# A change to a kernel

A Trainium2 kernel in Tile for eight cores. Each change is traced through the code before it is run; then its result is given, and at the end why.

## The inputs

From the reference program:

~~~python
kernel_name = 'mk_seq_preln_d1_jaxref_r8_9f2772'
_drawn_inputs = setup_float32
def setup_float32(seed: int=0):
    np.random.seed(seed)
    _w = jnp.asarray
    def _L0_attn_setup():
        import jax, jax.numpy as jnp
        import numpy as np
        NUM_HEADS = 1
        LN_EPS = 1e-05
        key = jax.random.key(0)
        ks = jax.random.split(key, 4)
        B, L, D = (8, 512, 128)
        x = jax.random.normal(ks[0], (B, L, D), dtype=jnp.float32)
        qkv_w = jax.random.normal(ks[1], (3 * D, D), dtype=jnp.float32) * np.float32(np.sqrt(1.0 / D))
        qkv_b = jnp.zeros((3 * D,), dtype=jnp.float32)
        proj_w = jax.random.normal(ks[2], (D, D), dtype=jnp.float32) * np.float32(np.sqrt(1.0 / D))
        proj_b = jnp.zeros((D,), dtype=jnp.float32)
        return {'x': x, 'norm_w': jnp.ones((D,), dtype=jnp.float32), 'norm_b': jnp.zeros((D,), dtype=jnp.float32), 'qkv_w': qkv_w, 'qkv_b': qkv_b, 'proj_w': proj_w, 'proj_b': proj_b}
    _L0_attn_in = _L0_attn_setup()
    def _L0_ffn_setup():
        import jax, jax.numpy as jnp
        import numpy as np
        E, D, F = (8, 128, 512)
        B, S = (4, 256)
        def _layernorm(x, g, b, eps=1e-05):
            mu = jnp.mean(x, axis=-1, keepdims=True)
            var = jnp.var(x, axis=-1, keepdims=True)
            return (x - mu) * jax.lax.rsqrt(var + eps) * g + b
        key = jax.random.key(0)
        ks = jax.random.split(key, 5)
        return {'input_features': jax.random.normal(ks[0], (B, S, D), jnp.float32), 'centroids': jax.random.normal(ks[1], (E, D), jnp.float32) * 0.1, 'ln_g': jnp.ones((E, D), jnp.float32), 'ln_b': jnp.zeros((E, D), jnp.float32), 'w1': jax.random.normal(ks[2], (E, F, D), jnp.float32) * (1.0 / np.sqrt(D).astype(np.float32)), 'b1': jnp.zeros((E, F), jnp.float32), 'w2': jax.random.normal(ks[3], (E, D, F), jnp.float32) * (1.0 / np.sqrt(F).astype(np.float32)), 'b2': jnp.zeros((E, D), jnp.float32)}
    _L0_ffn_in = _L0_ffn_setup()
    _d = {'L0_attn_x': _L0_attn_in['x'], 'L0_attn_norm_w': _L0_attn_in['norm_w'], 'L0_attn_norm_b': _L0_attn_in['norm_b'], 'L0_attn_qkv_w': _L0_attn_in['qkv_w'], 'L0_attn_qkv_b': _L0_attn_in['qkv_b'], 'L0_attn_proj_w': _L0_attn_in['proj_w'], 'L0_attn_proj_b': _L0_attn_in['proj_b'], 'L0_ffn_centroids': _L0_ffn_in['centroids'], 'L0_ffn_ln_g': _L0_ffn_in['ln_g'], 'L0_ffn_ln_b': _L0_ffn_in['ln_b'], 'L0_ffn_w1': _L0_ffn_in['w1'], 'L0_ffn_b1': _L0_ffn_in['b1'], 'L0_ffn_w2': _L0_ffn_in['w2'], 'L0_ffn_b2': _L0_ffn_in['b2']}
    _x0 = _d['L0_attn_x']
    _d['L0_attn_x'] = jax.random.normal(jax.random.fold_in(jax.random.key(0), 1), (16, 256, 128), dtype=_x0.dtype)
    del _x0
    return _d
def setup_float32(seed=0):
    import zlib
    import numpy as np
    out = dict(_drawn_inputs(seed))
    spreads = {'L0_attn_norm_w': (1.0, 0.2),
     'L0_attn_norm_b': (0.0, 0.1),
     'L0_attn_qkv_b': (0.0, 0.1),
     'L0_attn_proj_b': (0.0, 0.1),
     'L0_ffn_ln_g': (1.0, 0.2),
     'L0_ffn_ln_b': (0.0, 0.41),
     'L0_ffn_b1': (0.0, 0.422),
     'L0_ffn_b2': (0.0, 0.305)}
    factors = {}
    for name, (base, spread) in spreads.items():
        noise = np.random.default_rng([zlib.crc32(name.encode()), seed]).standard_normal(out[name].shape)
        drawn = base * np.exp(spread * noise) if base else spread * noise
        out[name] = jnp.asarray(drawn.astype(out[name].dtype))
    for name, factor in factors.items():
        out[name] = (out[name] * factor).astype(out[name].dtype)
    return out
def setup_inputs():
    return {k: jnp.asarray(v).astype(jnp.bfloat16) for k, v in setup_float32(0).items()}
~~~

## The kernel

This version passes the check below.

~~~python
import math
import concourse.bass as bass
from concourse import mybir
from concourse.libnrt import PhysicalAddress
from concourse.replica_groups import get_dma_mask_from_physical, logical_to_physical_core_id
FP32 = mybir.dt.float32
BF16 = mybir.dt.bfloat16
FP16 = mybir.dt.float16
I16 = mybir.dt.int16
I32 = mybir.dt.int32
ACTF = mybir.ActivationFunctionType
ALU = mybir.AluOpType
AX = mybir.AxisListType
EPS = 1e-5
CAP = 64
ALLAX = ("core_a", "core_b", "hbm")
def input_shard_spec():
    return {
        "L0_attn_x": (ALLAX, None, None),
        "L0_ffn_ln_g": (ALLAX, None),
        "L0_ffn_ln_b": (ALLAX, None),
        "L0_ffn_w1": (ALLAX, None, None),
        "L0_ffn_b1": (ALLAX, None),
        "L0_ffn_w2": (ALLAX, None, None),
    }
def bf16(v):
    m, e = math.frexp(v)
    return math.ldexp(round(m * 256), e - 8)
def kernel(tc, ins, outs):
    nc = tc.nc
    out = outs[0]
    groups = [list(range(8))]
    x = ins["L0_attn_x"]
    ET = mybir.EngineType
    with (
        tc.sbuf_pool(name="sb", bufs=1) as sb,
        tc.psum_pool(name="ps", bufs=7) as ps,
        tc.psum_pool(name="psd", bufs=1) as psd,
        tc.manual_schedule(engines={ET.PE, ET.Activation, ET.DVE, ET.Pool}),
    ):
        def T(shape, dt, name):
            return sb.tile(shape, dt, name=name)
        def PS(dt=FP32):
            n = 512 if dt == FP32 else 1024
            return ps.tile([128, n], dt, name="ps", tag="ps")
        mm = nc.tensor.matmul
        tr = nc.tensor.transpose
        V, A, G = nc.vector, nc.scalar, nc.gpsimd
        xb = T([128, 4, 128], BF16, "xb")
        nc.sync.dma_start(
            out=xb[:].rearrange("p (n j) d -> p n j d", j=2),
            in_=x[:, :, :].rearrange("n (p j) d -> p n j d", j=2),
        )
        A.preload_act_table_set("natural_log_exp_and_others")
        wqkv = T([128, 3, 128], BF16, "wqkv")
        A.dma_start(out=wqkv[:], in_=ins["L0_attn_qkv_w"][:, :].rearrange("(c p) d -> p c d", p=128))
        def zeros(eng, t):
            eng.memset(t.bitcast(FP32), 0.0)
        def col(name, src, eng):
            t = T([128, 1], BF16, name)
            eng.dma_start(out=t[:], in_=src.rearrange("(p o) -> p o", o=1))
            return t
        def row0(name, src, n, eng):
            t = T([128, n], BF16, name)
            zeros(V, t[:])
            eng.dma_start(out=t[0:1, :], in_=src)
            return t
        nwc = col("nwc", ins["L0_attn_norm_w"][:], nc.sync)
        w1s = T([128, 4, 128], BF16, "w1s")
        A.dma_start(out=w1s[:], in_=ins["L0_ffn_w1"][0, :, :].rearrange("(p c) d -> p c d", c=4))
        nbc = col("nbc", ins["L0_attn_norm_b"][:], nc.sync)
        bqp = row0("bqp", ins["L0_attn_qkv_b"][:].rearrange("(o f) -> o f", o=1), 384, nc.sync)
        b1p = row0("b1p", ins["L0_ffn_b1"][:, :], 512, nc.sync)
        c8 = T([128, 128], BF16, "c8")
        zeros(V, c8[:])
        nc.sync.dma_start(out=c8[0:8, :], in_=ins["L0_ffn_centroids"][:, :])
        wp = T([128, 128], BF16, "wp")
        nc.sync.dma_start(out=wp[:], in_=ins["L0_attn_proj_w"][:, :])
        pbc = col("pbc", ins["L0_attn_proj_b"][:], nc.sync)
        w2s = T([128, 512], BF16, "w2s")
        nc.sync.dma_start(out=w2s[:], in_=ins["L0_ffn_w2"][0, :, :])
        b2q = T([128, 4, 128], BF16, "b2q")
        zeros(V, b2q[:])
        for i in range(4):
            nc.sync.dma_start(out=b2q[8 * i:8 * i + 8, i, :], in_=ins["L0_ffn_b2"][:, :])
        pid = nc.sync.partition_id()
        b2p = T([128, 1024], BF16, "b2p")
        ohT = T([128, 128], BF16, "ohT")
        ohs = T([128, 128], BF16, "ohs")
        ident = T([128, 128], BF16, "ident")
        zeros(G, ident[:])
        G.affine_select(out=ident[:], in_=ident[:], compare_op=ALU.not_equal, fill=1.0, base=0,
                        pattern=[[-1, 128]], channel_multiplier=1)
        idm = T([128, 128], FP16, "idm")
        zeros(G, idm[:])
        G.affine_select(out=idm[:], in_=idm[:], compare_op=ALU.not_equal, fill=1.0, base=-1,
                        pattern=[[-1, 128]], channel_multiplier=1)
        G.memset(idm[0:1, 0:127], -1.0)
        gc = col("gc", ins["L0_ffn_ln_g"][0, :], nc.gpsimd)
        lbc = col("lbc", ins["L0_ffn_ln_b"][0, :], nc.gpsimd)
        ones = T([128, 128], BF16, "ones")
        V.memset(ones[:], 1.0)
        e0 = T([128, 128], BF16, "e0")
        zeros(V, e0[:])
        V.memset(e0[0:1, :], 1.0)
        e127 = T([128, 128], BF16, "e127")
        zeros(V, e127[:])
        V.memset(e127[0:1, 127:128], 1.0)
        z = T([128, 4, 130], FP16, "z")
        V.memset(z[:, :, 128:129], 1.0)
        z2 = T([128, 4, 130], BF16, "z2")
        EPS2 = EPS * EPS / (1.0 + EPS)
        eps1 = T([128, 1], FP32, "eps1")
        V.memset(eps1[:], EPS)
        eps2 = T([128, 1], FP32, "eps2")
        V.memset(eps2[:], EPS2)
        epc = T([128, 1], BF16, "epc")
        root = (128 * EPS2) ** 0.5
        hi = bf16(root)
        V.memset(epc[:], 0.0)
        V.memset(epc[0:1, :], hi)
        V.memset(epc[32:33, :], bf16(root - hi))
        ex = T([128, 4, 1], FP32, "ex")
        V.memset(ex[:], -0.5)
        exh = T([128, 4, 1], FP32, "exh")
        V.memset(exh[:], 0.5)
        bpt = T([128, 128], FP16, "bpt")
        zeros(V, bpt[:])
        icm = T([128, 137], FP16, "icm")
        V.memset(icm[:, 136:137], 1.0 / 128)
        id16 = T([128, 128], FP16, "id16")
        utri = T([128, 128], BF16, "utri")
        off = T([128, 32], BF16, "off")
        iop = T([128, 4], FP32, "iop")
        iot = T([128, 8 * CAP], I16, "iot")
        res = [T([128, 4, 256], BF16, f"res{k}") for k in range(4)]
        scr = psd.tile([128, 512], FP32, name="scr", tag="scr")
        def keep_busy(k):
            for _ in range(k):
                mm(scr[:, 0:128], ident[:], ident[:], start=True, stop=True)
        def power(out, in0, eps, exponent, name, eng=G):
            t = T(list(in0.shape), FP32, name)
            eng.tensor_scalar(out=t[:], in0=in0, scalar1=eps, scalar2=None, op0=ALU.add)
            G.tensor_tensor(out=out, in0=t[:], in1=exponent, op=ALU.pow)
        keep_busy(20)
        st = T([128, 4, 6], FP32, "st")
        mv = T([128, 4, 2], FP32, "mv")
        s12 = T([128, 4, 1], FP32, "s12")
        r12 = T([128, 4, 1], FP32, "r12")
        r1 = T([128, 4, 1], FP32, "r1")
        nwf = T([128, 2], FP32, "nwf")
        ba = T([128, 128], FP16, "ba")
        be = T([128, 128], BF16, "be")
        rho = T([128, 4, 1], FP32, "rho")
        def half(n):
            return slice(2 * n, 2 * n + 2)
        def norm(i):
            V.tensor_scalar(out=z[:, i, 0:128], in0=xb[:, i, :], scalar1=mv[:, i, 0:1],
                            scalar2=r12[:, i, :], op0=ALU.subtract, op1=ALU.mult)
        def stats(i):
            V.bn_stats(out=st[:, i, :], in_=xb[:, i, :])
        def aggr(i):
            V.bn_aggr(out=mv[:, i, :], in_=st[:, i, :])
        lv = T([128, 4, 1], FP32, "lv")
        lw = T([128, 4, 1], FP32, "lw")
        def root(out, in_, t, bias, exponent):
            A.activation(out=t, in_=in_, func=ACTF.Ln, bias=bias)
            A.activation(out=out, in_=t, func=ACTF.Exp, scale=exponent)
        def rstd(n):
            root(r12[:, half(n), :], mv[:, half(n), 1:2], lv[:, half(n), :], eps2[:], -0.5)
        stats(0)
        stats(1)
        aggr(0)
        aggr(1)
        rstd(0)
        stats(2)
        stats(3)
        aggr(2)
        aggr(3)
        G.tensor_copy(out=nwf[:, 0:1], in_=nwc[:])
        V.tensor_scalar(out=ba[:, 0:127], in0=idm[:, 0:127], scalar1=nwf[:, 0:1], scalar2=None, op0=ALU.mult)
        G.tensor_copy(out=ba[:, 127:128], in_=nbc[:])
        norm(0)
        norm(1)
        G.tensor_copy(out=nwf[:, 1:2], in_=gc[:])
        G.tensor_copy(out=be[:, 127:128], in_=lbc[:])
        G.tensor_scalar(out=be[:, 0:127], in0=idm[:, 0:127], scalar1=nwf[:, 1:2], scalar2=None, op0=ALU.mult)
        G.iota(iot[:], pattern=[[1, 8 * CAP]], base=0, channel_multiplier=0)
        pt = PS(BF16)
        for c in range(3):
            tr(pt[:, c * 128:(c + 1) * 128], wqkv[:, c, :], ident[:])
        wT = T([128, 384], FP16, "wT")
        A.copy(out=wT[:, 0:256], in_=pt[:, 0:256])
        rstd(1)
        A.copy(out=wT[:, 256:384], in_=pt[:, 256:384])
        V.tensor_copy(out=id16[:], in_=ident[:])
        norm(2)
        norm(3)
        V.tensor_scalar(out=icm[:, 0:128], in0=id16[:], scalar1=-1.0 / 128, scalar2=None, op0=ALU.add)
        keep_busy(3)
        w1T = T([128, 512], BF16, "w1T")
        pq = PS()
        mm(pq[:, 0:256], e127[:], bqp[:, 0:256], start=True, stop=False)
        mm(pq[:, 0:256], ba[:], wT[:, 0:256], start=False, stop=True)
        wqk = T([128, 256], FP16, "wqk")
        wv = T([128, 128], FP16, "wv")
        g = T([128, 2, 128], FP16, "g")
        t1 = T([128, 2, 128], FP16, "t1")
        nmx = T([128, 2], FP32, "nmx")
        pr = T([128, 2, 128], FP16, "pr")
        sm = T([128, 2], FP32, "sm")
        wsend = T([128, 2, 512], BF16, "wsend")
        dg = T([128, 4, 128], FP16, "dg")
        zT = T([128, 512], FP16, "zT")
        wpa = T([128, 138], FP16, "wpa")
        cb = T([128, 8], FP16, "cb")
        pg = [PS(), PS()]
        def gram(n):
            for j in range(2):
                zi = z[:, 2 * n + j, 1:129]
                mm(pg[n][:, 0:128], zi, zi, start=j == 0, stop=j == 1)
        def score(n):
            mm(pg[n][:, 256:384], wqk[:, 0:128], t1[:, n, :], start=True, stop=True)
        def neg_max(n):
            V.tensor_reduce(out=nmx[:, n:n + 1], in_=pg[n][:, 256:384], axis=AX.X, op=ALU.max, negate=True)
        def expo(n):
            A.activation(out=pr[:, n, :], in_=pg[n][:, 256:384], func=ACTF.Exp,
                         bias=nmx[:, n:n + 1], scale=1.0, accum_out=sm[:, n:n + 1])
        wall = [T([128, 8, 512], BF16, f"wall{k}") for k in range(2)]
        weights = tc.collective(replica_groups=groups, shared_outs=[w[:] for w in wall], sems=2)
        cw = weights.__enter__()
        incs = []
        def send_weights(k):
            incs.append(cw.remote_dma_broadcast_einops(wall[k][:], wsend[:, k, :], remote_sem=cw.sems[k],
                                                       repeat="R p f -> S p R f"))
        A.copy(out=wqk[:], in_=pq[:, 0:256])
        gram(0)
        pt1 = [PS(BF16), PS(BF16)]
        for c in range(4):
            tr(pt1[c // 2][:, c % 2 * 128:(c % 2 + 1) * 128], w1s[:, c, :], ident[:])
        A.activation(out=g[:, 0, :], in_=pg[0][:, 0:128], func=ACTF.Copy, scale=1.0 / 16)
        A.copy(out=w1T[:, 0:256], in_=pt1[0][:, 0:256])
        A.activation(out=lw[:], in_=mv[:, :, 1:2], func=ACTF.Ln, bias=eps1[:])
        pc = PS()
        mm(pc[:, 0:128], c8[:], ident[:], start=True, stop=True)
        ct = T([128, 8], FP16, "ct")
        pw1 = [PS(), PS()]
        for h in range(2):
            mm(pw1[h][:, 0:256], e127[:], b1p[:].rearrange("o (p c) -> o c p", c=4)[:, 2 * h:2 * h + 2, :],
               start=True, stop=False)
        mm(pg[0][:, 128:256], g[:, 0, :], wqk[:, 128:256], start=True, stop=True)
        gram(1)
        V.tensor_copy(out=ct[:], in_=pc[:, 0:8])
        V.tensor_copy(out=w1T[:, 256:512], in_=pt1[1][:, 0:256])
        A.copy(out=t1[:, 0, :], in_=pg[0][:, 128:256])
        A.activation(out=r1[:], in_=lw[:], func=ACTF.Exp, scale=-0.5)
        mm(pc[:, 128:136], icm[:, 0:128], ct[:], start=True, stop=True)
        V.reciprocal(out=s12[:], in_=r12[:])
        V.tensor_scalar(out=g[:, 1, :], in0=pg[1][:, 0:128], scalar1=1.0 / 16, scalar2=None, op0=ALU.mult)
        for h in range(2):
            mm(pw1[h][:, 0:256], be[:], w1T[:, h * 256:(h + 1) * 256], start=False, stop=True)
        score(0)
        mm(pg[1][:, 128:256], g[:, 1, :], wqk[:, 128:256], start=True, stop=True)
        for h in range(2):
            A.copy(out=wsend[:, 0, h * 256:(h + 1) * 256], in_=pw1[h][:, 0:256])
        V.scalar_tensor_tensor(out=rho[:], in0=r1[:], scalar=1.0, in1=s12[:], op0=ALU.add, op1=ALU.mult)
        V.tensor_copy(out=icm[:, 128:136], in_=pc[:, 128:136])
        neg_max(0)
        V.tensor_copy(out=t1[:, 1, :], in_=pg[1][:, 128:256])
        G.tensor_copy(out=bpt[:, 127:128], in_=pbc[:])
        send_weights(0)
        def diag(i, eng):
            eng.tensor_scalar(out=dg[:, i, :], in0=id16[:], scalar1=rho[:, i, :], scalar2=None, op0=ALU.mult)
        diag(0, G)
        diag(1, G)
        pzw = PS(FP16)
        pz, pt2 = pzw[:, 0:512], pzw[:, 512:1024].bitcast(BF16)
        for i in range(4):
            tr(pz[:, i * 128:(i + 1) * 128], z[:, i, 1:129], id16[:])
        pp = PS()
        mm(pp[:, 0:137], wp[:], icm[:, 0:137], start=True, stop=True)
        mm(pp[:, 144:152], idm[:], icm[:, 128:136], start=True, stop=True)
        score(1)
        mm(pq[:, 256:384], bqp[:, 256:384], e127[:], start=True, stop=False)
        mm(pq[:, 256:384], wT[:, 256:384], ba[:], start=False, stop=True)
        expo(0)
        V.tensor_copy(out=cb[:], in_=pp[:, 144:152])
        V.tensor_copy(out=wpa[:, 0:137], in_=pp[:, 0:137])
        neg_max(1)
        V.reciprocal(out=sm[:, 0:1], in_=sm[:, 0:1])
        A.copy(out=wv[:], in_=pq[:, 256:384])
        w2v = w2s[:].rearrange("d (p c) -> d c p", c=4)
        for c in range(4):
            tr(pt2[:, c * 128:(c + 1) * 128], w2v[:, c, :], ident[:])
        keep_busy(4)
        expo(1)
        wps = T([128, 2, 138], FP16, "wps")
        u = T([128, 2, 138], FP16, "u")
        m = T([128, 2, 138], FP16, "m")
        zc = T([128, 4, 8], FP32, "zc")
        pu = pg
        pm = [PS(), PS()]
        po = [PS(), PS()]
        pov = [p[:].rearrange("p (j f) -> p j f", j=2) for p in po]
        def own(n):
            for j in range(2):
                mm(pov[n][:, j, 128:129], ones[:], epc[:], start=j == 0, stop=False)
            for j in range(2):
                mm(pov[n][:, j, 0:128], dg[:, 2 * n + j, :], z[:, 2 * n + j, 0:128], start=False, stop=False)
        def attend(n):
            if n == 1:
                V.reciprocal(out=sm[:, n:n + 1], in_=sm[:, n:n + 1])
            V.tensor_scalar(out=wps[:, n, 0:137], in0=wpa[:, 0:137], scalar1=sm[:, n:n + 1], scalar2=None,
                            op0=ALU.mult)
            mm(pu[n][:, 0:137], pr[:, n, :], wps[:, n, 0:137], start=True, stop=True)
        def scores8(n, evac):
            for i in (2 * n, 2 * n + 1):
                mm(pp[:, 160 + 8 * i:168 + 8 * i], zT[:, i * 128:(i + 1) * 128], cb[:], start=True, stop=True)
            if evac:
                zc_evac(n)
        def zc_evac(n):
            V.tensor_tensor(out=zc[:, half(n), :],
                            in0=pp[:, 160 + 16 * n:176 + 16 * n].rearrange("p (i e) -> p i e", i=2),
                            in1=rho[:, half(n), :].to_broadcast([128, 2, 8]), op=ALU.mult)
        def mix(n):
            mm(pm[n][:, 0:137], wv[:], u[:, n, 0:137], start=False, stop=True)
        attend(0)
        for n in range(2):
            mm(pm[n][:, 0:137], bpt[:], icm[:, 0:137], start=True, stop=False)
        keep_busy(2)
        diag(2, V)
        A.copy(out=u[:, 0, 0:137], in_=pu[0][:, 0:137])
        A.copy(out=zT[:, 0:256], in_=pz[:, 0:256])
        A.copy(out=zT[:, 256:512], in_=pz[:, 256:512])
        own(0)
        mix(0)
        attend(1)
        diag(3, V)
        own(1)
        scores8(0, False)
        A.copy(out=u[:, 1, 0:137], in_=pu[1][:, 0:137])
        A.copy(out=wsend[:, 1, :], in_=pt2[:, 0:512])
        V.tensor_copy(out=m[:, 0, 0:137], in_=pm[0][:, 0:137])
        zc_evac(0)
        pa = [p[:, 256:384] for p in pm]
        pav = [p[:, 0:32].rearrange("p (j f) -> p j f", j=2) for p in pa]
        def affinity(n):
            for i in (2 * n, 2 * n + 1):
                mm(pav[n][:, i % 2, 0:9], zT[:, i * 128:(i + 1) * 128], m[:, n, 128:137], start=True, stop=True)
        def stream(n):
            for i in (2 * n, 2 * n + 1):
                mm(pov[n][:, i % 2, 0:128], zT[:, i * 128:(i + 1) * 128], m[:, n, 0:128], start=False, stop=i % 2 == 1)
        affinity(0)
        mix(1)
        A.copy(out=m[:, 1, 0:137], in_=pm[1][:, 0:137])
        stream(0)
        scores8(1, False)
        keep_busy(5)
        affinity(1)
        stream(1)
        G.affine_select(out=utri[:], in_=ones[:], compare_op=ALU.is_gt, fill=0.0, base=0,
                        pattern=[[1, 128]], channel_multiplier=-1)
        G.iota(off[:, 0:16].rearrange("p (j e) -> p j e", j=2), pattern=[[0, 2], [CAP, 8]], base=0,
               channel_multiplier=0, allow_small_or_imprecise_dtypes=True)
        G.iota(off[:, 16:32].rearrange("p (j k q) -> p j k q", j=2, q=2), pattern=[[0, 2], [2 * CAP, 4], [-CAP, 2]],
               base=CAP, channel_multiplier=0, allow_small_or_imprecise_dtypes=True)
        G.iota(iop[:], pattern=[[2 * CAP, 4]], base=0, channel_multiplier=1, allow_small_or_imprecise_dtypes=True)
        zeros(G, ohs[:])
        send_weights(1)
        aff = T([128, 4, 8], FP32, "aff")
        mx = T([128, 4, 1], FP32, "mx")
        oh = T([128, 4, 8], BF16, "oh")
        sl = T([128, 4, 8], FP32, "sl")
        slot = T([128, 4, 1], FP32, "slot")
        slh = T([128, 4, 1], FP16, "slh")
        P = T([128, 4, 8 * CAP], BF16, "P")
        v2 = T([128, 4, 1], FP32, "v2")
        junk = T([128, 4, 130], BF16, "junk")
        m2 = T([128, 4, 1], FP32, "m2")
        sbc = T([128, 512], FP16, "sbc")
        yf = T([128, 4, 128], FP32, "yf")
        def r_aff(n):
            V.tensor_tensor(out=aff[:, half(n), :], in0=pav[n][:, :, 0:8], in1=zc[:, half(n), :], op=ALU.add)
        def r_max(n):
            V.tensor_reduce(out=mx[:, half(n), :], in_=aff[:, half(n), :], axis=AX.X, op=ALU.max)
        def r_hot(n):
            V.tensor_tensor(out=oh[:, half(n), :], in0=aff[:, half(n), :],
                            in1=mx[:, half(n), :].to_broadcast([128, 2, 8]), op=ALU.is_equal)
            mm(pa[n][:, 64:80], e0[:], off[:, 16 * n:16 * n + 16], start=True, stop=False)
            mm(pa[n][:, 64:80], utri[:], oh[:, half(n), :].rearrange("p i e -> p (i e)"), start=False, stop=False)
            mm(pa[n][:, 72:80], ones[:], oh[:, 2 * n, :], start=False, stop=True)
        def r_mean(n):
            V.tensor_tensor(out=m2[:, half(n), :], in0=pav[n][:, :, 8:9], in1=mv[:, half(n), 0:1], op=ALU.add)
        def r_slot(n):
            for i in (2 * n, 2 * n + 1):
                V.scalar_tensor_tensor(out=sl[:, i, :], in0=pa[n][:, 64 + 8 * (i % 2):72 + 8 * (i % 2)], scalar=1.0,
                                       in1=oh[:, i, :], op0=ALU.mult, op1=ALU.mult, accum_out=slot[:, i, :])
        def perm(i):
            V.tensor_scalar(out=P[:, i, :], in0=iot[:], scalar1=slot[:, i, :], scalar2=None, op0=ALU.is_equal)
        def square(i):
            A.activation(out=junk[:, i, 0:129], in_=pov[i // 2][:, i % 2, 0:129], func=ACTF.Square,
                         scale=128 ** -0.5, accum_out=v2[:, i, :])
        def features(n):
            A.copy(out=z2[:, half(n), 0:128], in_=pov[n][:, :, 0:128])
        cm = T([128, 2], FP32, "cm")
        r_aff(0)
        r_mean(0)
        r_max(0)
        zc_evac(1)
        r_hot(0)
        r_aff(1)
        r_mean(1)
        r_max(1)
        r_slot(0)
        keep_busy(3)
        r_hot(1)
        keep_busy(3)
        perm(0)
        ohv = oh[:].rearrange("p (n j) e -> p n j e", j=2)
        pk = pa[0][:, 96:112].rearrange("p (n e) -> p n e", n=2)
        mm(pk, ones[:], ohv[:, :, 0, :], start=True, stop=False)
        mm(pk, ones[:], ohv[:, :, 1, :], start=False, stop=True)
        perm(1)
        r_slot(1)
        perm(2)
        V.tensor_copy(out=slh[:], in_=slot[:])
        perm(3)
        def logs(n):
            A.activation(out=lv[:, half(n), :], in_=v2[:, half(n), :], func=ACTF.Ln)
        def deviations(n):
            A.activation(out=z2[:, half(n), 128:129], in_=lv[:, half(n), :], func=ACTF.Exp, scale=0.5)
        square(0)
        square(1)
        features(0)
        logs(0)
        features(1)
        deviations(0)
        square(2)
        square(3)
        logs(1)
        deviations(1)
        r2 = T([128, 4, 1], FP32, "r2")
        al = T([128, 4, 1], FP32, "al")
        r2p = T([128, 4, 1], FP32, "r2p")
        vs = T([128, 4, 1], FP32, "vs")
        power(r2[:], v2[:], EPS - EPS2, ex[:], "vr2")
        G.tensor_tensor(out=al[:], in0=mx[:], in1=r2[:], op=ALU.mult)
        G.tensor_scalar(out=r2p[:], in0=r2[:], scalar1=1.0, scalar2=None, op0=ALU.add)
        zeros(G, b2p[:])
        nc.sync.dma_start(out=b2p[127:128, :], in_=ins["L0_ffn_b2"][:, :].rearrange("(o e) d -> o (e d)", o=1))
        for k in range(2):
            cw.wait_inc(cw.sems[k], incs[k], acquire=[wall[k][:]])
        weights.__exit__(None, None, None)
        zgs = T([128, 8, 128], BF16, "zgs")
        zgv = zgs[:].rearrange("p (k q) (h s) -> p k q h s", q=2, h=2)
        pgz = [PS(), PS(), PS()]
        pb = PS()
        gv = [p[:].rearrange("p (k q s) -> p k q s", k=4, q=2) for p in pgz]
        for i in range(2):
            mm(pgz[0][:], z2[:, i, 1:129], P[:, i, :], start=i == 0, stop=i == 1)
        keep_busy(3)
        for i in range(4):
            mm(pb[:, i * 128:(i + 1) * 128], slh[:, i, :].to_broadcast([128, 128]), id16[:], start=True, stop=True)
        for i in range(2, 4):
            for h in range(2):
                mm(pgz[1 + h][:, 0:256], z2[:, i, 1:129],
                   P[:, i, :].rearrange("p (k q s) -> p k q s", k=4, q=2)[:, :, 1 - h, :], start=i == 2, stop=i == 3)
        for q in range(2):
            A.copy(out=zgv[:, :, q, q, :], in_=gv[0][:, :, q, :])
        A.copy(out=yf[:, half(0), :], in_=pov[0][:, :, 0:128])
        V.tensor_tensor(out=ohs[:, 0:32].rearrange("p (i e) -> p i e", i=4), in0=oh[:],
                        in1=z2[:, :, 128:129].to_broadcast([128, 4, 8]), op=ALU.mult)
        flag = T([128, 1], I32, "flag")
        V.tensor_reduce(out=cm[:, 0:1], in_=pa[0][:, 96:112], axis=AX.X, op=ALU.max)
        V.tensor_reduce(out=cm[:, 1:2], in_=pa[0][:, 96:112], axis=AX.X, op=ALU.add)
        V.tensor_copy(out=sbc[:, 0:256], in_=pb[:, 0:256])
        V.scalar_tensor_tensor(out=flag[:], in0=cm[:, 1:2], scalar=CAP - 512.0, in1=cm[:, 0:1], op0=ALU.add,
                               op1=ALU.max)
        for k in (0, 2):
            V.tensor_copy(out=zgv[:, k:k + 2, 0, 1, :],
                          in_=pgz[1][:, k * 64:k * 64 + 128].rearrange("p (k s) -> p k s", k=2))
        A.copy(out=zgv[:, :, 1, 0, :], in_=pgz[2][:, 0:256].rearrange("p (k s) -> p k s", k=4))
        A.copy(out=yf[:, half(1), :], in_=pov[1][:, :, 0:128])
        V.tensor_copy(out=sbc[:, 256:512], in_=pb[:, 256:512])
        PT = T([128, 4, 512], BF16, "PT")
        def ptile(k):
            V.tensor_scalar(out=PT[:, k, :], in0=sbc[:], scalar1=iop[:, k:k + 1], scalar2=None, op0=ALU.is_equal)
        base = T([128, 4, 128], FP32, "base")
        hT = T([128, 8, 512], BF16, "hT")
        ys = T([128, 4, 2, 128], BF16, "ys")
        py = [None] * 8
        pf = [None] * 2
        ph1 = {}
        def up_part(e, n):
            if e not in ph1:
                ph1[e] = PS()
            h = (n + e) % 2
            for c in range(4):
                mm(ph1[e][:, c * 128 + h * CAP:c * 128 + (h + 1) * CAP], wall[0][:, e, c * 128:(c + 1) * 128],
                   zgs[:, e, h * CAP:(h + 1) * CAP], start=True, stop=True)
        def up(e):
            if e in ph1:
                ph = ph1[e]
                up_part(e, 1)
            else:
                ph = PS()
                for c in range(4):
                    mm(ph[:, c * 128:(c + 1) * 128], wall[0][:, e, c * 128:(c + 1) * 128], zgs[:, e, :],
                       start=True, stop=True)
            if e % 2 == 0:
                A.activation(out=hT[:, e, :], in_=ph[:], func=ACTF.Relu)
            else:
                V.tensor_scalar(out=hT[:, e, :], in0=ph[:], scalar1=0.0, scalar2=None, op0=ALU.max)
        def down(e):
            py[e] = PS()
            o = py[e][:, 0:128]
            for c in range(4):
                mm(o, hT[:, e, c * 128:(c + 1) * 128], wall[1][:, e, c * 128:(c + 1) * 128], start=c == 0, stop=c == 3)
        def yevac(k):
            lo, hi = slice(0, CAP), slice(CAP, 128)
            A.copy(out=ys[lo, k, 0, :], in_=py[2 * k][lo, 0:128])
            A.copy(out=ys[hi, k, 1, :], in_=py[2 * k][hi, 0:128])
            for n, rows in ((0, hi), (1, lo)):
                if k == 0:
                    V.tensor_copy(out=ys[rows, k, n, :], in_=py[2 * k + 1][rows, 0:128])
                else:
                    A.copy(out=ys[rows, k, n, :], in_=py[2 * k + 1][rows, 0:128])
        def scatter(k, n):
            for j in range(2):
                i = 2 * n + j
                mm(pf[n][:, j * 128:(j + 1) * 128], PT[:, k, i * 128:(i + 1) * 128], ys[:, k, n, :],
                   start=False, stop=(k == 3 and j == 1))
        lo, hi = slice(0, CAP), slice(CAP, 128)
        def gate():
            A.activation(out=al[:], in_=al[:], func=ACTF.Exp, scale=-1.0)
            G.tensor_scalar(out=al[:], in0=al[:], scalar1=1.0, scalar2=None, op0=ALU.add)
            G.tensor_tensor(out=vs[:], in0=al[:], in1=v2[:], op=ALU.mult)
            G.tensor_tensor(out=vs[:], in0=al[:], in1=vs[:], op=ALU.mult)
            G.tensor_tensor(out=al[:], in0=vs[:], in1=ex[:], op=ALU.pow)
        for e in (0, 2, 1):
            up_part(e, 0)
        many = nc.values_load(flag[0:1, 0:1], engines=(ET.PE, ET.Activation, ET.DVE))
        up(0)
        up(1)
        up(2)
        gate()
        for i in range(4):
            G.tensor_scalar(out=base[:, i, :], in0=yf[:, i, :], scalar1=r2p[:, i, :], scalar2=m2[:, i, :],
                            op0=ALU.mult, op1=ALU.add)
        up(3)
        ptile(0)
        up(4)
        down(0)
        ptb = py[0][:, 256:320].bitcast(BF16)
        tr(ptb, ohs[:], ident[:])
        down(1)
        yevac(0)
        A.copy(out=ohT[:], in_=ptb)
        ptile(1)
        up(5)
        down(2)
        up(6)
        down(3)
        pf[0], pf[1] = psd.tile([128, 512], FP32, name="pf0", tag="scr"), PS()
        for i in range(4):
            mm(pf[i // 2][:, i % 2 * 128:(i % 2 + 1) * 128], ohT[:], b2q[:, i, :], start=i % 2 == 0, stop=False)
        scatter(0, 0)
        yevac(1)
        ptile(2)
        up(7)
        down(4)
        scatter(0, 1)
        down(5)
        yevac(2)
        ptile(3)
        down(6)
        down(7)
        scatter(1, 0)
        scatter(1, 1)
        scatter(2, 0)
        V.tensor_copy(out=ys[lo, 3, 0, :], in_=py[6][lo, 0:128])
        V.tensor_copy(out=ys[hi, 3, 1, :], in_=py[6][hi, 0:128])
        A.copy(out=ys[hi, 3, 0, :], in_=py[7][hi, 0:128])
        A.copy(out=ys[lo, 3, 1, :], in_=py[7][lo, 0:128])
        scatter(3, 0)
        scatter(2, 1)
        scatter(3, 1)
        z2T = T([128, 512], BF16, "z2T")
        hd = T([128, 4, 512], BF16, "hd")
        wgt = T([128, 8], FP32, "wgt")
        ohd = T([128, 4, 8], FP32, "ohd")
        with tc.If(many > CAP):
            V.tensor_scalar(out=wgt[:], in0=off[:, 0:8], scalar1=-1.0, scalar2=8.0 * CAP, op0=ALU.mult, op1=ALU.add)
            for i in range(4):
                V.tensor_tensor(out=ohd[:, i, :], in0=oh[:, i, :], in1=wgt[:], op=ALU.mult)
            V.tensor_reduce(out=mx[:], in_=ohd[:], axis=AX.X, op=ALU.max)
            V.tensor_tensor(out=ohd[:], in0=ohd[:], in1=mx[:].to_broadcast([128, 4, 8]), op=ALU.is_equal)
            V.tensor_tensor(out=ohd[:], in0=ohd[:], in1=al[:].to_broadcast([128, 4, 8]), op=ALU.mult)
            V.memset(al[:], 0.0)
            pT = PS(BF16)
            for i in range(4):
                tr(pT[:, i * 128:(i + 1) * 128], z2[:, i, 1:129], ident[:])
            A.copy(out=z2T[:], in_=pT[:, 0:512])
            ph = [PS(), PS()]
            pd = PS()
            for e in range(8):
                for c in range(4):
                    mm(ph[c % 2][:], wall[0][:, e, c * 128:(c + 1) * 128], z2T[:], start=True, stop=True)
                    A.activation(out=hd[:, c, :], in_=ph[c % 2][:], func=ACTF.Relu)
                for i in range(4):
                    tok = slice(i * 128, (i + 1) * 128)
                    mm(pd[:, tok], z2T[:, tok], b2p[:, e * 128:(e + 1) * 128], start=True, stop=False)
                    for c in range(4):
                        mm(pd[:, tok], hd[:, c, tok], wall[1][:, e, c * 128:(c + 1) * 128], start=False, stop=c == 3)
                for i in range(4):
                    V.scalar_tensor_tensor(out=base[:, i, :], in0=pd[:, i * 128:(i + 1) * 128],
                                           scalar=ohd[:, i, e:e + 1], in1=base[:, i, :], op0=ALU.mult, op1=ALU.add)
        fin = [T([128, 2, 128], BF16, f"fin{n}") for n in range(2)]
        for i in range(4):
            V.scalar_tensor_tensor(out=fin[i // 2][:, i % 2, :], in0=pf[i // 2][:, i % 2 * 128:(i % 2 + 1) * 128],
                                   scalar=al[:, i, :], in1=base[:, i, :], op0=ALU.mult, op1=ALU.add)
        ov = out[:, :, :].rearrange("(r n) (p j) d -> p r n (j d)", r=8, j=2)
        src = [fin[n][:].rearrange("p i d -> p (i d)") for n in range(2)]
        with tc.collective(replica_groups=groups, shared_outs=[r[:] for r in res], sems=4) as cc2:
            send_to_rank0(tc, cc2, res, src)
        with tc.If(pid == 0):
            for n in range(2):
                nc.sync.dma_start(out=ov[:, 0, n, :], in_=src[n])
            for n in range(2):
                nc.sync.dma_start(out=ov[:, 1:4, n, :], in_=res[2 * n][:, 1:4, :])
                nc.sync.dma_start(out=ov[:, 4:8, n, :], in_=res[2 * n + 1][:])
def send_to_rank0(tc, cc, res, src):
    for arm in tc.SwitchCoreId([mybir.EngineType.Pool], n=128):
        rank = arm.logical % 8
        first = arm.logical - rank
        node = getattr(arm, "node_id_4", 0)
        p0 = logical_to_physical_core_id(first, node)
        if rank == 0:
            total = [0, 0]
            for r in range(1, 8):
                pr = logical_to_physical_core_id(first + r, node)
                total[r // 4] += bin(get_dma_mask_from_physical(pr, p0)).count("1")
            cc.wait_entry_barrier(synchronizes=[r[:] for r in res])
            for k in range(4):
                cc.wait_inc(cc.sems[k], total[k % 2], acquire=[res[k][:]])
        else:
            mask = get_dma_mask_from_physical(arm.pa.phys, p0)
            pa = PhysicalAddress.from_phys(p0)
            for n in range(2):
                k = 2 * n + rank // 4
                cc.remote_dma(res[k][:, rank % 4, :], src[n], remote_sem=cc.sems[k], pid=pa.pnc, routing_id=pa.rid,
                              dma_engine_mask=mask)
~~~

## The check

Each version is built for the chip and then run in the instruction-level simulator with its race detector on. The run must end, and the outputs must be finite and agree with the reference within bounds. A version can fail by a data race, a semaphore race, a deadlock, NaN or inf, wrong values, a read of memory that it has not written, or a refusal by the build. The simulator fills memory that was never written with NaN and refuses most reads of bytes that still belong to an earlier tile. Tile gives a tile its slot at its first write; tiles of one tag take their slots in the order in which the code first writes them, while other ready work may be reordered; a deadlock over slots is found when the kernel is built. The race detector takes semaphore waits and drains, with what follows from them, as order. Queue order serves between TensorE's matmuls and transposes, except in the row-tile case below; on another engine it does not order a compute instruction's write after an earlier compute instruction's read, whatever the distance. It also counts as data races, when nothing orders them, two engines on one PSUM bank and 32-partition quadrant, reads included; two matmuls from different row tiles of one tiling mode into one bank and quadrant; and two Pool instructions in which different Q7 cores both read or both write the same 16 partitions, the cores being counted from each operand's start partition. A wait on an engine's compute instruction covers its earlier compute instructions. Most reads of SBUF or PSUM bytes last written under another tensor's name are refused, padding included.

## Change 1, to the kernel above

~~~diff
--- before.py
+++ after.py
@@ -414,6 +414,7 @@
         r_slot(0)
         keep_busy(3)
         r_hot(1)
+        G.tensor_copy(out=slh[:, half(0), :], in_=slot[:, half(0), :])
         keep_busy(3)
         perm(0)
         ohv = oh[:].rearrange("p (n j) e -> p n j e", j=2)
@@ -422,8 +423,8 @@
         mm(pk, ones[:], ohv[:, :, 1, :], start=False, stop=True)
         perm(1)
         r_slot(1)
+        G.tensor_copy(out=slh[:, half(1), :], in_=slot[:, half(1), :])
         perm(2)
-        V.tensor_copy(out=slh[:], in_=slot[:])
         perm(3)
         def logs(n):
             A.activation(out=lv[:, half(n), :], in_=v2[:, half(n), :], func=ACTF.Ln)
@@ -454,11 +455,11 @@
         zgs = T([128, 8, 128], BF16, "zgs")
         zgv = zgs[:].rearrange("p (k q) (h s) -> p k q h s", q=2, h=2)
         pgz = [PS(), PS(), PS()]
-        pb = PS()
         gv = [p[:].rearrange("p (k q s) -> p k q s", k=4, q=2) for p in pgz]
         for i in range(2):
             mm(pgz[0][:], z2[:, i, 1:129], P[:, i, :], start=i == 0, stop=i == 1)
         keep_busy(3)
+        pb = PS()
         for i in range(4):
             mm(pb[:, i * 128:(i + 1) * 128], slh[:, i, :].to_broadcast([128, 128]), id16[:], start=True, stop=True)
         for i in range(2, 4):
@@ -468,12 +469,10 @@
         for q in range(2):
             A.copy(out=zgv[:, :, q, q, :], in_=gv[0][:, :, q, :])
         A.copy(out=yf[:, half(0), :], in_=pov[0][:, :, 0:128])
-        V.tensor_tensor(out=ohs[:, 0:32].rearrange("p (i e) -> p i e", i=4), in0=oh[:],
-                        in1=z2[:, :, 128:129].to_broadcast([128, 4, 8]), op=ALU.mult)
+        V.tensor_copy(out=sbc[:, 0:256], in_=pb[:, 0:256])
         flag = T([128, 1], I32, "flag")
         V.tensor_reduce(out=cm[:, 0:1], in_=pa[0][:, 96:112], axis=AX.X, op=ALU.max)
         V.tensor_reduce(out=cm[:, 1:2], in_=pa[0][:, 96:112], axis=AX.X, op=ALU.add)
-        V.tensor_copy(out=sbc[:, 0:256], in_=pb[:, 0:256])
         V.scalar_tensor_tensor(out=flag[:], in0=cm[:, 1:2], scalar=CAP - 512.0, in1=cm[:, 0:1], op0=ALU.add,
                                op1=ALU.max)
         for k in (0, 2):
@@ -482,6 +481,8 @@
         A.copy(out=zgv[:, :, 1, 0, :], in_=pgz[2][:, 0:256].rearrange("p (k s) -> p k s", k=4))
         A.copy(out=yf[:, half(1), :], in_=pov[1][:, :, 0:128])
         V.tensor_copy(out=sbc[:, 256:512], in_=pb[:, 256:512])
+        V.tensor_tensor(out=ohs[:, 0:32].rearrange("p (i e) -> p i e", i=4), in0=oh[:],
+                        in1=z2[:, :, 128:129].to_broadcast([128, 4, 8]), op=ALU.mult)
         PT = T([128, 4, 512], BF16, "PT")
         def ptile(k):
             V.tensor_scalar(out=PT[:, k, :], in0=sbc[:], scalar1=iop[:, k:k + 1], scalar2=None, op0=ALU.is_equal)
@@ -489,6 +490,7 @@
         hT = T([128, 8, 512], BF16, "hT")
         ys = T([128, 4, 2, 128], BF16, "ys")
         py = [None] * 8
+        pairs, banks = [None] * 3, [None] * 4
         pf = [None] * 2
         ph1 = {}
         def up_part(e, n):
@@ -512,19 +514,20 @@
             else:
                 V.tensor_scalar(out=hT[:, e, :], in0=ph[:], scalar1=0.0, scalar2=None, op0=ALU.max)
         def down(e):
-            py[e] = PS()
-            o = py[e][:, 0:128]
+            if e % 2 == 0 or e == 7:
+                bank = PS()
+                py[e] = bank[:, 0:128]
+                banks[e // 2] = bank
+                if e < 6:
+                    py[e + 1] = bank[:, 128:256]
+                    pairs[e // 2] = bank[:, 0:256].rearrange("p (n d) -> p n d", n=2)
+            o = py[e]
             for c in range(4):
                 mm(o, hT[:, e, c * 128:(c + 1) * 128], wall[1][:, e, c * 128:(c + 1) * 128], start=c == 0, stop=c == 3)
         def yevac(k):
             lo, hi = slice(0, CAP), slice(CAP, 128)
-            A.copy(out=ys[lo, k, 0, :], in_=py[2 * k][lo, 0:128])
-            A.copy(out=ys[hi, k, 1, :], in_=py[2 * k][hi, 0:128])
-            for n, rows in ((0, hi), (1, lo)):
-                if k == 0:
-                    V.tensor_copy(out=ys[rows, k, n, :], in_=py[2 * k + 1][rows, 0:128])
-                else:
-                    A.copy(out=ys[rows, k, n, :], in_=py[2 * k + 1][rows, 0:128])
+            A.copy(out=ys[lo, k, :, :], in_=pairs[k][lo, :, :])
+            A.copy(out=ys[hi, k, :, :], in_=pairs[k][hi, ::-1, :])
         def scatter(k, n):
             for j in range(2):
                 i = 2 * n + j
@@ -551,9 +554,9 @@
         ptile(0)
         up(4)
         down(0)
-        ptb = py[0][:, 256:320].bitcast(BF16)
+        down(1)
+        ptb = banks[0][:, 256:320].bitcast(BF16)
         tr(ptb, ohs[:], ident[:])
-        down(1)
         yevac(0)
         A.copy(out=ohT[:], in_=ptb)
         ptile(1)
~~~

### Trace

1. The diff, in order.
- `slh`: one V copy of `[128,4,1]` becomes two G copies of halves, after `r_hot(1)` and after `r_slot(1)`.
- `pb = PS()` moves below the `pgz[0]` matmuls and `keep_busy(3)` (tag `ps`, 7 slots).
- V order: `sbc[:, 0:256]` moves before the `cm` reductions, and the `ohs` product moves after `sbc[:, 256:512]`.
- New lists `pairs` and `banks`. In `down`, experts 0/1, 2/3 and 4/5 share a bank at columns 0:128 and 128:256, while 6 and 7 keep their own.
- `yevac`: four copies become two A copies, the second with a `::-1` view.
- `ptb` comes from `banks[0]`, and its transpose moves after `down(1)`.

2. The G copies. `slot[:, half(0), :]` is written by `r_slot(0)` through `accum_out=slot[:, i, :]` for i=0,1, and that call stands before the first copy. `r_slot(1)` writes i=2,3 before the second copy. All four columns of `slh` are therefore written before `mm(pb..., slh[:, i, :].to_broadcast(...))`. Legality: both operands are SBUF tiles, and by the Trainium skill's GPSIMD page only PSUM is closed to that engine. Slot values are integers below 8·64 plus overflow, at most about 1000, so fp16 holds them exactly, as the V copy did. Both operands start at partition 0, so each core owns the same 16 partitions as in its neighbours.

3. Can the G copies close a cycle? The first sits on Pool behind `zeros(G, ohs[:])` and `send_weights(1)`. The send needs `wsend[:, 1, :]` from A, whose source is `pt2`, written long before. Its peers make their sends without anything that follows here. `r_slot(0)` needs `utri` and `off`, which G issues ahead of the send. The second copy needs V's `r_slot(1)`, which needs PE's `r_hot(1)`, and neither waits for G work after the copy. Behind the copies come `power(...)`, `al`, `r2p` and the collective wait, so PE's need for `slh` is met before Pool reaches any of those. V reaches `sbc[:, 0:256]` after `r_slot(1)`. No cycle closes.

4. `pb` moved. A slot is taken at first write. The order of first writes before was `pgz[0]`, `pb`, `pgz[1]`, `pgz[2]`, and it is the same now, because the `pgz[1 + h]` matmuls follow the `pb` loop in both. Room: `pm[0]`, `pm[1]`, `po[0]`, `po[1]` may be held, leaving three for `pgz[0]`, `pb`, `pgz[1]`. `pgz[2]` needs a fourth, and `pm[1]` is last read by `r_slot(1)` on V, ahead of all this. That releases without any later PE work.

5. V reordering. `sbc[:, 0:256]` reads `pb`, whose four matmuls precede it in the code. `flag` still follows both `cm` reductions. `ohs[:, 0:32]` needs `oh` and `z2[:, :, 128:129]` from `deviations`, both earlier, and it is read only by `tr(ptb, ohs[:], ident[:])`, much later. Columns 32:128 come from `zeros(G, ohs[:])`. V does not wait on a reader of `ohs` in between. Closed.

6. `down` by hand.
- e=0: new bank; `py[0]` = 0:128, `py[1]` = 128:256, `pairs[0]` = `[128, 2, 128]`.
- e=1: no allocation, `o = py[1]`.
- e=2 and e=4 likewise for indices 1 and 2.
- e=6: `PS()`, no pair, since `e < 6` fails. e=7: `PS()` again.

`banks[3]` is overwritten at e=7 but never read. `py[6][lo, 0:128]` now indexes a 128-wide view instead of a tile, with the same range.

7. Does the second group's `start` damage the first? `down(1)` runs four matmuls from `start=c == 0` to `c == 3` after `down(0)`'s c=3. The Trainium skill's PSUM page says the flag clears bits over the whole bank but leaves the data. `py[0]` needs no further accumulation, so its sums stay. For pair 1, `down(2)`, `up(6)`, `down(3)`: the middle call writes another bank. For pair 2, `scatter(0, 1)` between the two writes `pf[1]`. No two groups are open at once in a bank.

8. `ptb`: fp32 columns 256:320 bitcast to 128 bf16, beyond both pair halves; unit step and even count, so each transposed pair fills one aligned word. It too clears only bits. `yevac(0)` comes after the transpose in the code, so A reads columns 0:256 after the bank's PE writes under Tile's bank tracking. `ohT` is read by A afterwards. No reader on V remains for pair 0, so fewer engines meet on that bank.

9. `yevac` values. Rows 0–63: `ys[lo,k,0]` gets `py[2k]` and `ys[lo,k,1]` gets `py[2k+1]`. Rows 64–127 with the reversed middle axis: `ys[hi,k,0]` gets `py[2k+1]` and `ys[hi,k,1]` gets `py[2k]`. The removed copies gave: `py[2k]` lo to 0 and hi to 1; `py[2k+1]` with `(0, hi), (1, lo)`. All eight blocks agree.

10. Is `[hi, ::-1, :]` legal? With count 2 and step 128 it starts at column 128 and steps -128, then runs 1 over 128 elements. It stays inside columns 0:256 of one bank, and partitions still come from dim 0 starting at 64. The Trainium skill's SBUF page reports VectorE reads with a backward later step working; it gives no such measurement for ScalarE reading PSUM, though a pattern there is also a start address and step/count pairs. Whether the indexing code accepts a negative slice step is not in the printed lines. The view itself breaks no stated rule.

11. Slots from the FFN on, in first-write order: `ph1[0]`, `ph1[2]`, `ph1[1]`, ph3, ph4, bank01, ph5, bank23, ph6, `pf[1]`, ph7, bank45, py6, py7. Each ph frees after its relu, bank01 after `ohT`, bank23 after `yevac(1)`. At `pf[1]` the tiles still unread are bank23 and possibly ph6. By py7 those that may be held are `pf[1]`, bank45, py6 and py7, well under 7. A's order of relu 4, `yevac(0)`, `ohT`, relu 6, `yevac(1)` follows PE's order, so each wait looks backwards. `up(5)` does not need A's `yevac(0)` except through a slot, and `yevac(0)` needs only `down(0)`, `down(1)` and `tr`. No cycle. The `If` arm adds four tiles beside `pf[1]`, which fits.

12. Weighing. The copies, the order of slots, the accumulation groups and the block mapping all close. The riskiest new access is `pairs[k][hi, ::-1, :]`: its values are settled by the swap `(0, hi), (1, lo)` it replaces, and its addresses stay within `bank[:, 0:256]`. What remains is a possible refusal of a negative step by the builder, for which no line speaks. The forecast is a pass.

Verdict before the run: it passes the check (chance of passing: 83 in 100).

### Result

The version passed the check.

## Why change 1 passed

A near version read memory that it had not written, or went out of bounds:

~~~text
concourse.bass_interp.WorkerFailure: Worker process crashed during simulation: 2 (exit code 1), 3 (exit code 1), 4 (exit code 1), 5 (exit code 1), 6 (exit code 1), 7 (exit code 1)
Worker 2 raised RuntimeError: Attempt to read data for psum tensor ps_645 (id: 35) accessed memory that's potentially conflicting with
- ps_588 (line 45, id: 27)
(The other workers' errors are in this exception's `raised`, and on stderr.)
~~~

From that version to this one:

~~~diff
--- before.py
+++ after.py
@@ -517,7 +517,8 @@
             if e % 2 == 0 or e == 7:
                 bank = PS()
-                py[e], py[e ^ 1] = bank[:, 0:128], bank[:, 128:256]
+                py[e] = bank[:, 0:128]
                 banks[e // 2] = bank
                 if e < 6:
+                    py[e + 1] = bank[:, 128:256]
                     pairs[e // 2] = bank[:, 0:256].rearrange("p (n d) -> p n d", n=2)
             o = py[e]
~~~

The easiest break is the binding of `py[6]` and `py[7]`. Under `if e % 2 == 0 or e == 7:` both experts take a fresh `bank`, and each must keep its own. The line `py[e] = bank[:, 0:128]`, with `py[e + 1]` set only under `if e < 6:`, gives `py[6]` the first bank and `py[7]` the second.

In the near version `py[e], py[e ^ 1] = bank[:, 0:128], bank[:, 128:256]` ran also at e=7. Since 7 ^ 1 is 6, it rebound `py[6]` to columns 128:256 of expert 7's bank. `down(7)` writes only columns 0:128 there, while `V.tensor_copy(out=ys[lo, 3, 0, :], in_=py[6][lo, 0:128])` comes later. That read, or the `hi` copy after it, is the one refused, for the two versions differ only in what `py[6]` names after `down(7)`: the message says the read of `ps_645` met bytes potentially conflicting with the earlier tile `ps_588`. The rule is the check's refusal of bytes still belonging to an earlier tile.

For the shared pairs, the code completes one expert's four matmuls before the next starts. The Trainium skill's PSUM page says `first_mm` clears bits, not data, so the finished sums survive.

The trace in hindsight. The forecast was right. Step 6 decided it: separate banks for 6 and 7, and no pair because `e < 6` fails; step 7 closed the bank sharing. Step 11 is false twice, harmlessly. "the tiles still unread are bank23 and possibly ph6" omits ph5, whose relu on V may also be pending; with `pf[1]` that makes four of seven slots, since the `ohT` matmuls into `pf` wait for A's `ohT` copy and so for every read of bank01. "pf[1], bank45, py6 and py7" omits bank23: `down(7)` does not wait for `yevac(1)`, so five may be held, again under seven. Three smaller slips change nothing either. Step 3 puts the collective wait on Pool, but `cw.wait_inc` as called here runs nothing and holds no engine; the later reads of `wall[k]` wait for the count. Step 8 says that A reads `ohT`, but A reads `ptb` and writes `ohT`, which PE reads. Step 9 compares four blocks per pair, not eight. The result settles step 10's doubt: the build and simulator accept `pairs[k][hi, ::-1, :]`; what the chip does with that ScalarE read is not run.

To carry over. When results kept in a list become views of shared banks, run the allocation branch for every index, above all the unpaired last ones, and check that no later call rebinds an entry to columns that nobody writes.
